# A change to a kernel

A Trainium2 kernel in raw Bass. Each change is traced through the code before it is run; then its result is given, and at the end why.

## The inputs

From the reference program:

~~~python
kernel_name = 'mk_seq_preln_d1_jaxref_r8_3629d3'
~~~

The reference program's inputs, by name, type and shape:

~~~text
L0_attn_x: float32 [8, 512, 128]
L0_attn_norm_w: float32 [128]
L0_attn_W_in: float32 [512, 128]
L0_attn_conv_w: float32 [256, 1, 4]
L0_attn_conv_b: float32 [256]
L0_attn_W_dt: float32 [256, 256]
L0_attn_b_dt: float32 [256]
L0_attn_W_B: float32 [16, 256]
L0_attn_W_C: float32 [16, 256]
L0_attn_A_log: float32 [256, 16]
L0_attn_D_param: float32 [256]
L0_attn_W_out: float32 [128, 256]
L0_attn_residual_scale: float32 []
L0_ffn_Wg: float32 [128, 16]
L0_ffn_w1: float32 [16, 128, 512]
L0_ffn_w2: float32 [16, 512, 128]
~~~

## The kernel

This version passes the check below. Parts that the changes do not touch are left out, as marked.

~~~python
from contextlib import ExitStack
import concourse.bass as bass
from concourse import mybir
ALU = mybir.AluOpType
ACT = mybir.ActivationFunctionType
AX_X = mybir.AxisListType.X
F32 = mybir.dt.float32
BF16 = mybir.dt.bfloat16
I32 = mybir.dt.int32
P = 128
SEG = 10
SLOT = SEG + 1
# ... lines 13 to 23 left out
def at_least(eng, sem, n):
    if isinstance(n, int) and n <= 0:
        return
    eng.wait_ge(sem, n)
def mamba_moe(nc, x, norm_w, W_in, conv_w, conv_b, W_dt, b_dt, W_B, W_C, A_log, D_param, W_out,
# ... lines 29 to 31 left out
    E, _, F = w1.shape
# ... lines 33 to 36 left out
    NWIN = (NSEG + SPW - 1) // SPW
    TILES = B * GRID // P
    TOK = B * T
    NT = TOK // P
    CAP = (TOK + E - 1) // E
    FC = F // P
    CT = CAP // P
# ... lines 44 to 52 left out
    with ExitStack() as ctx:
        def sb(name, shape, dt=F32):
            return ctx.enter_context(nc.sbuf_tensor(name, shape, dt))
        def sem(name):
            return ctx.enter_context(nc.semaphore(name))
# ... lines 58 to 95 left out
        iota_i = sb("iota_i", [P, P], I32)
# ... lines 97 to 114 left out
        bst2 = sb("bst2", [P, TILES, 6])
        mv2 = sb("mv2", [P, TILES, 2])
# ... lines 117 to 131 left out
        ps = ctx.enter_context(nc.psum_tensor("ps", [P, 8, 512], F32))
        CBANK = (3, 4)
        YB, PA, PB = 5, 6, 7
# ... lines 135 to 182 left out
        op_done = sem("op_done"); x1_done = sem("x1_done"); st2_done = sem("st2_done")
        rstd2_done = sem("rstd2_done"); h2_ready = sem("h2_ready"); h2T_done = sem("h2T_done")
        h2T_ready = sem("h2T_ready"); lg_done = sem("lg_done"); lg_ready = sem("lg_ready")
        stat_step = sem("stat_step"); stat2_step = sem("stat2_step")
# ... lines 187 to 194 left out
        def residual(o):
            return (xx, xnb) if o == NWIN - 1 else (xxr, h2b)
        def place_of(S):
            return S // SPW, S % SPW
        dAf = scr[:]
        hf_ = h[:].rearrange("p r c -> p (r c)")
        NS = E * CT
        def take(area, start, *shape):
            n = 1
            for d in shape:
                n *= d
            flat = area[:, start:start + n]
            names = "abcd"[:len(shape)]
            pat = " ".join(names)
# ... lines 209 to 227 stand in the diff
        AHEAD = 6
        xTs, o = take(z, o, 2, CAP)
        hTs, _ = take(hf_, 0, 2, FC, CAP)
        o = 0
        lga, o = take(dAf, o, NT * E)
# ... lines 233 to 260 stand in the diff
        totp = bst2[:].rearrange("p i c -> p (i c)")[:, 0:E]
        sidx = sb("sidx", [P, NS], I32)
        gidx = sb("gidx", [P, NS], I32)
        PRE, SLOTS, GATES = 0, 6, 7
# ... lines 265 to 271 stand in the diff
        tot_ready = sem("tot_ready"); pre_mm = sem("pre_mm"); pre_read = sem("pre_read")
        hi_ready = sem("hi_ready"); lo_ready = sem("lo_ready"); places_in = sem("places_in")
        gtw_done = sem("gtw_done"); slots_done = sem("slots_done"); gates_done = sem("gates_done")
        gs_ready = sem("gs_ready"); idx_ready = sem("idx_ready")
        xeT_done = sem("xeT_done"); xeT_ready = sem("xeT_ready"); up_done = sem("up_done")
        relu_a = sem("relu_a"); relu_b = sem("relu_b"); down_done = sem("down_done")
        fin_made = sem("fin_made"); xxe_ready = sem("xxe_ready")
        def sp_tail(sp):
            sp.dma_start(lga, lg_d.rearrange("(p k) e -> p (k e)", p=P)).then_inc(ld_lg, 16)
# ... lines 281 to 298 left out
        def pool_tail(pool):
            def gather(e):
                at_least(pool, xin_ready, e - WR + 1)
# ... lines 302 to 305 left out
                                            bass.IndirectOffsetOnAxis(ap=gidx[:, i:i + 1], axis=0),
                                            bounds_check=TOK - 1, oob_is_err=False).then_inc(gathered[e % WR], 16)
            def scatter(e):
                for t in range(CT):
                    i = CT * e + t
                    pool.indirect_dma_start(outr, bass.IndirectOffsetOnAxis(ap=sidx[:, i:i + 1], axis=0),
# ... lines 312 to 318 stand in the diff
                gather(e)
            pool.wait_ge(idx_ready, 2)
            for e in range(E):
                pool.wait_ge(fin_made, e + 1)
                scatter(e)
# ... lines 324 to 339 stand in the diff
                act.copy(xTs[:, q, :], ps[:, q, 0:CAP]).then_inc(xeT_ready, 1)
            def relu(e, q):
                act.wait_ge(up_done, 2 * e + 1)
                at_least(act, down_done, e - 1)
                act.activation(hTs[:, q, 0:2].rearrange("p c s -> p (c s)"), ps[:, 2 + 2 * q, :],
                               ACT.Relu).then_inc(relu_a, 1)
            def keep_xx(e, k):
                at_least(act, fin_made, e - WR + 1)
                act.copy(xxe[:, k], xs[:, k, :, DM:2 * DM]).then_inc(xxe_ready, 1)
            def take_in(e, k, loads):
                act.wait_ge(gathered[k], 16 * CT * loads)
                at_least(act, xeT_done, e - 1)
                act.copy(xin[:, k % 2], xs[:, k, :, 0:DM]).then_inc(xin_ready, 1)
# ... lines 353 to 365 left out
            with act.Fori(0, E // WR - 1) as g:
                for k in range(2, WR + 2):
                    turn_in(WR * g + k + 1, (k + 1) % 2)
                    relu(WR * g + k, k % 2)
                    take_in(WR * g + k + 2, (k + 2) % WR, g + 1 + (k + 2) // WR)
                    keep_xx(WR * g + k + 2, (k + 2) % WR)
# ... lines 372 to 417 stand in the diff
            dve.wait_ge(ex_done, 1)
            step(dve.tensor_reduce(se, v3(ex), AX_X, ALU.add))
            step(dve.reciprocal(gw, se))
            for f in range(3):
# ... lines 422 to 428 stand in the diff
                                     op0=ALU.add, op1=ALU.add).then_inc(idx_ready, 1)
            def relu(e, q):
                dve.wait_ge(up_done, 2 * e + 2)
                at_least(dve, down_done, e - 1)
                dve.tensor_scalar(hTs[:, q, 2:4].rearrange("p c s -> p (c s)"), ps[:, 3 + 2 * q, :], 0.0, None,
                                  ALU.max).then_inc(relu_b, 1)
            def take_out(e, k, before):
# ... lines 436 to 438 left out
                for t in range(CT):
                    ins = dve.scalar_tensor_tensor(out=fin[:, k, t, :], in0=ps[:, 6 + k % 2, t * P:(t + 1) * P],
                                                   scalar=gs[:, bass.ds(CT * e + t, 1)], in1=xxe[:, k, t, :],
                                                   op0=ALU.mult, op1=ALU.add)
# ... lines 443 to 445 left out
            dve.tensor_reduce(gs, ps[:, GATES, 0:3 * NS].rearrange("p (f c) -> p c f", c=NS), AX_X,
                              ALU.add).then_inc(gs_ready, 1)
# ... lines 448 to 463 left out
                if e + 2 < E:
                    relu(e + 2, e % 2)
        def pe_tail(pe):
            pe.wait_ge(tot_ready, 1)
            pe.matmul(ps[:, PRE, 0:E], tri[:], tot, start=True, stop=True).then_inc(pre_mm, 1)
# ... lines 469 to 485 stand in the diff
                pe.wait_ge(xin_ready, e + 1)
                at_least(pe, xeT_ready, e - 1)
                for t in range(CT):
                    ins = pe.transpose(ps[:, k, t * P:(t + 1) * P], xin[:, k, t, :], ident[:])
                ins.then_inc(xeT_done, 1)
# ... lines 491 to 541 left out
        def _(sp):
# ... lines 543 to 547 left out
            sp.dma_start(rs[:], residual_scale.unsqueeze(0).to_broadcast([P, 1])).then_inc(ld_small, 16)
# ... lines 549 to 583 left out
            def spread_b(S):
# ... lines 585 to 587 left out
                sp.dma_start(bb[:, S % RING, :], b_d[w, s].rearrange("(o n) c -> o (n c)", o=1)
                             .to_broadcast([P, NST * BS])).then_inc(ld_bb[S % RING], 16)
# ... lines 590 to 595 left out
            def spread_cp(S):
# ... lines 597 to 599 left out
                sp.dma_start(cc4[:, S % RING, :], c_d[w, s].rearrange("(o n) c -> o (n c)", o=1)
                             .to_broadcast([P, NP * BS])).then_inc(ld_cc[S % RING], 16)
# ... lines 602 to 612 left out
            def store_out(o, n):
                sp.wait_ge(h2_ready, o + 1)
                res, nrm2 = residual(o)
# ... lines 616 to 634 left out
            sp.dma_start(b0b[:].rearrange("p n b -> p (n b)"),
                         b0_d.rearrange("(o n) b -> o (n b)", o=1).to_broadcast([P, NST * B])).then_inc(ld_b0, 16)
# ... lines 637 to 670 left out
        def _(pool):
# ... lines 672 to 676 left out
            def ln_pool(v, part):
# ... lines 678 to 682 left out
                def step(ins):
                    n[0] += 1
                    ins.then_inc(ln_small, 1)
                    pool.wait_ge(ln_small, LNK * (v - 1) + n[0])
                if part == 0:
                    step(pool.tensor_tensor(lnp[:, 6:8, :], mv[:, :, 1].unsqueeze(1).to_broadcast([P, 2, TILES]),
                                            eps2[:], ALU.add))
                    step(pool.tensor_tensor(lnp[:, 0, :], lnp[:, 6, :], neghalf_e[:], ALU.pow))
                elif part == 1:
                    step(pool.tensor_tensor(lnp[:, 1, :], lnp[:, 7, :], neghalf_e[:], ALU.pow))
                    step(pool.tensor_tensor(nmean, mv[:, :, 0], minus4[:], ALU.mult))
                else:
                    step(pool.tensor_tensor(lnp[:, 2:4, :], nmean.unsqueeze(1).to_broadcast([P, 2, TILES]),
                                            lnp[:, 0:2, :], ALU.mult))
                    step(pool.tensor_tensor(a1, lnp[:, 0, :], ones4[:], ALU.add))
            def ln_pool_first():
                pool.wait_ge(ln_stat, 1)
                pool.tensor_tensor(lnp[:, 7, :], mv[:, :, 1], eps2[:, 1, :], ALU.add).then_inc(ln_first, 1)
                pool.tensor_tensor(nmean, mv[:, :, 0], minus4[:], ALU.mult).then_inc(ln_first, 1)
# ... lines 702 to 704 left out
                pool.tensor_tensor(lnp[:, 3, :], nmean, lnp[:, 1, :], ALU.mult).then_inc(ln_first, 1)
                pool.tensor_tensor(lnp[:, 6, :], mv[:, :, 1], eps2[:, 0, :], ALU.add).then_inc(ln_first, 1)
# ... lines 707 to 709 left out
                pool.tensor_tensor(lnp[:, 2, :], nmean, lnp[:, 0, :], ALU.mult).then_inc(ln_first, 1)
                pool.tensor_tensor(a1, lnp[:, 0, :], ones4[:], ALU.add).then_inc(ln_first, 1)
            def make_u(v, hf):
# ... lines 713 to 715 left out
                pool.tensor_tensor(u[:, v % 2, hf, :], dtb[:, v % 2, hf, :], xc[:, v % 3, hf, :],
                                   ALU.mult).then_inc(u_done, 1)
            def products(S, halves=range(H)):
# ... lines 719 to 725 left out
                for hf in halves:
                    us = cols(u[:, w % 2], hf)[:, :, SEG * s + 1:SEG * s + 1 + SEG]
                    for n0 in (0, nn):
                        o = hr[:, hf * RH + n0 * B:hf * RH + (n0 + nn) * B, 1:SLOT]
                        pool.tensor_tensor(
                            o.rearrange("p (n b) t -> p n b t", b=B),
                            us.unsqueeze(1).to_broadcast([P, nn, B, SEG]),
                            bb[:, S % RING, n0 * BS:(n0 + nn) * BS].rearrange("p (n b t) -> p n b t", b=B, t=SEG),
                            ALU.mult).then_inc(bm_done, 1)
            def c_last(S):
# ... lines 736 to 741 left out
                pool.tensor_tensor(m, m, cc4[:, S % RING, :].rearrange("p (r t) -> p r t", t=SEG)[:, :, 0:n]
                                   .unsqueeze(1).to_broadcast([P, H, NP * B, n]),
                                   ALU.mult).then_inc(cp_last if S == LS else cp_done, 1)
            def split_c(v):
                pool.wait_ge(cs_ready, v + 1)
                at_least(pool, st_cd, 16 * PARTS * v)
                for part in range(1, PARTS):
                    src = cs[:, part - 1]
                    pool.tensor_tensor(cs[:, part], src, upper_half(src), ALU.subtract).then_inc(cs_split, 1)
                    pool.wait_ge(cs_split, 2 * v + part)
            def root(k):
                pool.wait_ge(s8_ready, k + 1)
                pool.tensor_tensor(nrm8[:], s8[:], guard8[:], ALU.add).then_inc(nrt_done, 1)
                pool.wait_ge(nrt_done, k + 1)
                pool.tensor_tensor(fac8[:], nrm8[:], neghalf_e[0:B, 0:1], ALU.pow).then_inc(rec_done, 1)
            def out_pool(o):
                pool.wait_ge(st2_done, o + 1)
                pool.tensor_tensor(ve2[:], mv2[:, :, 1], eps_ln, ALU.add).then_inc(rstd2_done, 1)
                pool.tensor_tensor(nmean2[:], mv2[:, :, 0], minus4[:], ALU.mult).then_inc(rstd2_done, 1)
                pool.wait_ge(rstd2_done, 4 * o + 1)
                pool.tensor_tensor(rstd2[:], ve2[:], neghalf_e[:], ALU.pow).then_inc(rstd2_done, 1)
                pool.wait_ge(rstd2_done, 4 * o + 3)
                pool.tensor_tensor(nbias2[:], nmean2[:], rstd2[:], ALU.mult).then_inc(rstd2_done, 1)
            pool.wait_ge(const_dve, 1)
            ln_pool_first()
            pool.memset(tri[:], 1.0).then_inc(const_pool, 1)
            pool.wait_ge(const_pool, 3)
            pool.affine_select(out=tri[:], in_=tri[:], compare_op=ALU.is_gt, fill=0.0, base=0,
                               pattern=[[1, P]], channel_multiplier=-1).then_inc(const_pool, 1)
            pool.iota(iota_i[:], [[1, P]], base=0, channel_multiplier=0).then_inc(const_pool, 1)
# ... lines 772 to 777 left out
            root(0)
            products(0, [0])
            make_u(0, 1)
            products(0, [1])
            for S in range(NSEG):
                w, s = place_of(S)
# ... lines 784 to 791 stand in the diff
                    if s == 0 and w > 0:
                        ln_pool(v2, 0)
                    if s == 1:
                        if w == 0:
                            ln_pool(v2, 0)
                    if s == 2:
# ... lines 798 to 801 left out
                if s == 4 and v1 < NWIN:
                    make_u(v1, 0)
                if S + 1 < NSEG:
                    products(S + 1, [0])
                    if s == 3 and 0 <= o < NWIN - 2:
                        out_pool(o)
# ... lines 808 to 813 stand in the diff
        def _(act):
            act.dma_start(win_n, W_in.rearrange("(k p) c -> p k c", p=P)).then_inc(ld_tap, 16)
            act.dma_start(conv_c[:], conv_w.rearrange("(k p) o t -> p k (o t)", p=P)).then_inc(ld_tap, 16)
            act.dma_start(nw[:], norm_w.rearrange("(p o) -> p o", o=1)).then_inc(ld_small, 16)
            act.dma_start(cbh[:], conv_b.rearrange("(k p) -> p k", p=P), allow_slow_non_contiguous=True).then_inc(ld_small, 16)
            act.wait_ge(ld_tap, 32)
            for k in range(TAPS):
                ins = act.activation(nat[:, k, :], win_n[:, 0, :], ACT.Identity, scale=conv_c[:, 0, k:k + 1])
            ins.then_inc(taps_a, 1)
            act.wait_ge(ld_small, 16 * N_SMALL)
            act.activation(asc[:], asc[:], ACT.Tanh, scale=0.1).then_inc(asc_s, 1)
            act.wait_ge(asc_s, 1)
            act.activation(asc[:], asc[:], ACT.Exp, scale=10.0).then_inc(asc_s, 1)
            act.wait_ge(asc_s, 2)
            act.mul(asc[:], asc[:], -1.0 / 16.0).then_inc(asc_s, 1)
            act.activation(rs[:], rs[:], ACT.Tanh, scale=0.5).then_inc(rs_s, 1)
# ... lines 830 to 832 left out
            def evac_xT(v):
                act.wait_ge(xT_done, v + 1)
                at_least(act, g_done, 2 * v)
                act.copy(xnT[:].rearrange("p b t -> p (b t)"), bank(PA)).then_inc(xnT_ready, 1)
            def decay(G):
# ... lines 838 to 841 left out
                elif S == 0:
                    act.wait_ge(tanh_done, 1)
                elif g == 0:
# ... lines 845 to 848 left out
                act.activation(region(G)[:, 0:(r1 - r0) * SLOT].rearrange("p (r c) -> p r c", c=SLOT)[:, :, 1:1 + n],
                               zall[:, r0:r1, SEG * s:SEG * s + n], ACT.Exp, scale=16.0).then_inc(exp_done, 1)
            def square_last(S, part):
# ... lines 852 to 855 left out
                act.activation(sqb[:].rearrange("p (b r) -> p r b", b=B)[:, r0 // B:r1 // B, :],
                               rows(h, S % RING)[:, r0:r1, SEG].rearrange("p (r b) -> p r b", b=B),
                               ACT.Square).then_inc(sq_done, 1)
            def norm_x(v):
                act.wait_ge(ln_small, LNK * v)
                at_least(act, xT_done, v)
                for i in range(TILES):
                    ins = act.activation(xnb[:, i, :], xt[:, i, :], ACT.Identity, scale=lnp[:, 1, i:i + 1],
                                         bias=lnp[:, 3, i:i + 1])
                ins.then_inc(xn_ready, 1)
            def add_norm(v):
                at_least(act, st_xx, 16 * v)
                for i in range(TILES):
                    ins = act.activation(xx[:, i, :], xt[:, i, :], ACT.Identity, scale=lnp[:, 4, i:i + 1],
                                         bias=lnp[:, 2, i:i + 1])
                ins.then_inc(xx_made, 1)
            def silu_x(v, hf):
# ... lines 873 to 876 left out
                src = bankc((PA, PB)[hf])
                act.activation(thx[:, hf, :], src, ACT.Tanh, bias=cbh[:, hf:hf + 1])
                act.activation(xc[:, v % 3, hf, :], src, ACT.Identity, bias=cbh[:, hf:hf + 1]).then_inc(x_read, 1)
# ... lines 880 to 884 left out
            def half_tanh_dt(v, hf):
                at_least(act, u_done, H * (v - 1))
                act.wait_ge(dt_done, 2 * v + hf + 1)
                act.activation(dtb[:, v % 2, hf, :], bankc((PA, PB)[hf]), ACT.Tanh, scale=0.5,
                               bias=bdt[:, hf:hf + 1]).then_inc(dt_read, 1)
            def evac_bc(v):
# ... lines 891 to 895 left out
                act.copy(cs[:, 0].rearrange("p (s b t) -> p b s t", s=SPW, b=B),
# ... lines 897 to 899 left out
                act.copy(bsb[32:32 + NST].rearrange("p s b t -> p b s t"),
                         grp(ps[32:32 + NST, PB, 0:B * COLS])[:, :, 1:COLS]
                         .rearrange("p b (s t) -> p b s t", t=SEG)).then_inc(bsb_ready, 1)
            def log_dt(v):
                act.wait_ge(dt_read, 2 * (v + 1))
                act.activation(dtb[:, v % 2], dtb[:, v % 2], ACT.Ln, scale=-0.5, bias=sgb[:, 0:1]).then_inc(ln_step, 1)
            def clamp_dt(v):
                act.wait_ge(ln_step, v + 1)
                act.activation(dtb[:, v % 2], dtb[:, v % 2], ACT.Tanh, scale=-0.5 / 0.0495,
                               bias=spb[:, 0:1]).then_inc(dt_step, 1)
            def scale_dt(v):
                act.wait_ge(dt_step, 2 * v + 1)
                act.activation(dtb[:, v % 2], dtb[:, v % 2], ACT.Copy, scale=0.0495 / 0.5, bias=0.0505).then_inc(dt_step, 1)
                act.wait_ge(dt_step, 2 * (v + 1))
            def make_h2(o):
                act.wait_ge(rstd2_done, 4 * (o + 1))
                res, nrm2 = residual(o)
# ... lines 917 to 921 left out
                for i in range(TILES):
                    ins = act.activation(nrm2[:, i, :], res[:, i, :], ACT.Identity, scale=rstd2[:, i:i + 1],
                                         bias=nbias2[:, i:i + 1])
                ins.then_inc(h2_ready, 1)
            def evac_h2T(o):
                act.wait_ge(h2T_done, o + 1)
                at_least(act, lg_done, o)
                act.copy(h2T[:].rearrange("p i m -> p (i m)"), bank(PB)).then_inc(h2T_ready, 1)
            def steps_tanh(v, half, k0, k1):
                if v >= NWIN:
                    return
                at_least(act, exp_done, NG * (SPW * (v - 1) + HALF * (half + 1)))
                t0 = half * HALF * SEG
                t1 = t0 + HALF * SEG
                for k in range(k0, k1):
                    hf, n = k // NST, k % NST
                    ins = act.activation(zrow[:, k, :, t0:t1],
                                         dtb[:, v % 2, hf, :].rearrange("p (b c) -> p b c", b=B)[:, :, 1 + t0:1 + t1],
                                         ACT.Tanh, scale=asc[:, hf, n:n + 1])
                if k1 == H * NST:
                    ins.then_inc(tanh_done, 1)
                elif v == 0 and half == 0:
# ... lines 944 to 946 left out
            act.activation(wT[:, 4:8, :].rearrange("p k c -> p (k c)"), bank(1), ACT.Identity,
                           scale=nwh[:, 0:1]).then_inc(w_x1, 1)
            act.wait_ge(wtr_done, 3)
            act.activation(wT[:, 8:10, :].rearrange("p k c -> p (k c)"), ps[:, 2, 0:2 * P], ACT.Identity, scale=nwh[:, 0:1])
            act.copy(wT[:, 10:12, :].rearrange("p k c -> p (k c)"), ps[:, 2, 2 * P:4 * P])
            evac_xT(0)
            act.wait_ge(wtr_done, 4)
            act.copy(wT[:, 12:16, :].rearrange("p k c -> p (k c)"), bank(3)).then_inc(w_rest, 1)
            act.wait_ge(wtr_done, 5)
            act.copy(wT[:, 16:18, :].rearrange("p k c -> p (k c)"), ps[:, 4, 0:2 * P]).then_inc(w_out, 1)
# ... lines 957 to 970 left out
            for S in range(NSEG):
                w, s = place_of(S)
                v1, v2, o = w + 1, w + 2, w - 1
                prep, ln, out_ = v1 < NWIN, v2 < NWIN, o >= 0
# ... lines 975 to 983 left out
                elif s == 1:
# ... lines 985 to 987 left out
                elif s == 2:
# ... lines 989 to 993 left out
                elif s == 3:
# ... lines 995 to 1000 left out
                elif s == 4:
                    if out_:
                        make_h2(o)
                elif s == 5:
# ... lines 1005 to 1009 left out
                elif s == 0:
                    steps_tanh(w, 1, 9, 10)
                elif s == 1:
                    steps_tanh(w, 1, 22, 23)
                elif s == 2:
                    steps_tanh(w, 1, 29, 30)
                elif s == 3:
                    steps_tanh(v1, 0, 1, 3)
                elif s == 4:
                    steps_tanh(v1, 0, 14, 15)
                elif s == 5:
# ... lines 1021 to 1031 left out
                if s == (3 if w == NWIN - 1 else 4) and out_:
# ... lines 1033 to 1038 left out
                elif s == 0:
                    steps_tanh(w, 1, 10, 22)
                elif s == 1:
# ... lines 1042 to 1047 left out
                elif s == 2:
# ... lines 1049 to 1056 left out
                elif s == 3:
                    steps_tanh(v1, 0, 3, 14)
                elif s == 4:
# ... lines 1060 to 1062 left out
                elif s == 5:
# ... lines 1064 to 1068 left out
        def _(dve):
# ... lines 1070 to 1079 left out
            dve.memset(guard8[:], (1e-8 / MAX_NORM) ** 2)
            dve.memset(spb[:], -0.0505 * 0.5 / 0.0495)
            dve.memset(sgb[:], 0.5 + 2.0 ** -24)
            dve.memset(ones_w[:], 1.0)
            dve.memset(ones_b[:], 1.0)
            dve.wait_ge(const_dve, 4)
            dve.memset(bass.AP(tensor=sel[:].tensor, offset=sel[:].offset, ap=[sel[:].ap[0], [B + 1, B]]),
                       1.0 / MAX_NORM ** 2)
            dve.memset(cdg[:], 0.0).then_inc(const_dve, 1)
            def ln_stats(v, src, b6, m2, ready, count, step, done):
                dve.wait_ge(ready, count)
                for i in range(TILES):
                    ins = dve.bn_stats(b6[:, i, :], src[:, i, :])
                ins.then_inc(step, 1)
                dve.wait_ge(step, v + 1)
                dve.memset(pad[:], 0.0)
                for i in range(TILES):
                    ins = dve.bn_aggr(m2[:, i, :], b6[:, i, :])
                ins.then_inc(done, 1)
            def ln_in(v):
                src, ready, count = ((xt, ld_x0, 64), (xxr, ld_x1, 32), (xt, ld_x, 32 * (v - 1)))[min(v, 2)]
                ln_stats(v, src, bst, mv, ready, count, stat_step, ln_stat)
            def norm_x(v):
                src = (xt, xxr)[v]
                if v == 0:
# ... lines 1105 to 1108 left out
                for i in range(TILES):
                    ins = dve.tensor_scalar(xnb[:, i, :], src[:, i, :], lnp[:, 1, i:i + 1], lnp[:, 3, i:i + 1],
                                            ALU.mult, ALU.add)
                ins.then_inc(xn_ready, 1)
            def add_norm(v):
                src = (xt, xxr)[v]
# ... lines 1115 to 1117 left out
                for i in range(TILES):
                    ins = dve.tensor_scalar(xx[:, i, :], src[:, i, :], lnp[:, 4, i:i + 1], lnp[:, 2, i:i + 1],
                                            ALU.mult, ALU.add)
# ... lines 1121 to 1132 left out
            def scale_dt():
                dve.wait_ge(dt_step, 1)
                dve.tensor_scalar(dtb[:, 0], dtb[:, 0], 0.0495 / 0.5, 0.0505, ALU.mult, ALU.add).then_inc(dt_step, 1)
            def make_xc(v, hf):
                dve.wait_ge(x_read, 2 * v + hf + 1)
                dve.scalar_tensor_tensor(out=xc[:, v % 3, hf, :], in0=thx[:, hf, :], scalar=1.0,
                                         in1=xc[:, v % 3, hf, :], op0=ALU.add, op1=ALU.mult).then_inc(xc_ready, 1)
            def make_gate(v, hf):
                dve.wait_ge(tg_done, 2 * v + hf + 1)
                dve.scalar_tensor_tensor(out=sgn[:, v % 2, hf, :], in0=sgn[:, v % 2, hf, :], scalar=1.0,
                                         in1=bankc((PA, PB)[hf]), op0=ALU.add, op1=ALU.mult).then_inc(sg_made, 1)
            def take_norm(k):
                dve.wait_ge(nrm_done, k + 1)
                dve.tensor_reduce(s8[:], ps[0:B, YB, NCOL:NCOL + H * NST], AX_X, ALU.add).then_inc(s8_ready, 1)
            def restart(k, last):
                dve.wait_ge(fac_done, k + 1)
                at_least(dve, y_done, k - RING + 1)
                dve.scalar_tensor_tensor(
                    out=rows(h, k % RING)[:, :, 0].rearrange("p (r b) -> p r b", b=B),
                    in0=ps[:, YB, FCOL:FCOL + B].unsqueeze(1).to_broadcast([P, H * NST, B]), scalar=1.0,
                    in1=last.rearrange("p (r b) -> p r b", b=B), op0=ALU.min, op1=ALU.mult).then_inc(h0_ready, 1)
            def gate_y(S):
# ... lines 1155 to 1159 left out
                dve.tensor_tensor(
# ... lines 1161 to 1163 left out
                    ALU.mult).then_inc(yg_done, 1)
            def scan(S, g):
# ... lines 1166 to 1172 left out
                dve.tensor_tensor_scan(hs, region(G)[:, 0:(r1 - r0) * SLOT], hs, 0.0, ALU.mult, ALU.add).then_inc(gscan, 1)
            def last_step():
# ... lines 1175 to 1177 left out
                for g in range(NG):
# ... lines 1179 to 1181 left out
                    dve.tensor_tensor(sqb[:, r0:r1], hr[:, r0:r1, 0],
                                      region(G)[:, 0:(r1 - r0) * SLOT].rearrange("p (r c) -> p r c", c=SLOT)[:, :, 1],
                                      ALU.mult).then_inc(gscan, 1)
                dve.wait_ge(gscan, NG * NSEG)
                dve.wait_ge(bm_done, 4 * NSEG)
                dve.tensor_tensor(hr[:, :, 1], hr[:, :, 1], sqb[:], ALU.add).then_inc(last_done, 1)
            def last_y():
# ... lines 1189 to 1197 left out
                for hf in range(H):
                    ins = dve.tensor_reduce(yl[:, hf], hr[:, hf, :, 0:n, :], AX_X, ALU.add)
                ins.then_inc(last_done, 1)
                dve.wait_ge(last_done, 2)
                for hf in range(H):
                    ins = dve.scalar_tensor_tensor(out=yl[:, hf], in0=xl[:, hf], scalar=dpar[:, hf:hf + 1], in1=yl[:, hf],
                                                   op0=ALU.mult, op1=ALU.add)
                ins.then_inc(last_done, 1)
                dve.wait_ge(last_done, 3)
                for hf in range(H):
                    ins = dve.tensor_tensor(yg[:, w % 2, hf, :, 3 + SEG * s:3 + SEG * s + n], yl[:, hf], sl[:, hf], ALU.mult)
                ins.then_inc(yg_done, 1)
            def c_mult(S, j, n0, n1):
# ... lines 1211 to 1217 left out
                dve.tensor_tensor(m, m, ps[:, bk, c0:c0 + (n1 - n0) * BS].rearrange("p (r t) -> p r t", t=SEG)[:, :, 0:n]
                                  .unsqueeze(1).to_broadcast([P, H, (n1 - n0) * B, n]),
                                  ALU.mult).then_inc(cm_done, 2 if (n0, n1) == CGRP[j] else 1)
            def add_out(o):
                dve.wait_ge(op_done, o + 1)
                res = residual(o)[0]
                if res is xxr:
                    dve.wait_ge(ld_xx, 16 * (o + 1))
                else:
                    dve.wait_ge(xx_made, NWIN)
                dve.scalar_tensor_tensor(out=res[:].rearrange("p i m -> p (i m)"), in0=bank(PA), scalar=rs[:, 0:1],
                                         in1=res[:].rearrange("p i m -> p (i m)"), op0=ALU.mult,
                                         op1=ALU.add).then_inc(x1_done, 1)
            def out_stats(o):
                ln_stats(o, residual(o)[0], bst2, mv2, x1_done, o + 1, stat2_step, st2_done)
            def evac_lg(o):
                dve.wait_ge(lg_done, o + 1)
                at_least(dve, st_lg, 32 * o)
                bk, c0 = (YB, LCOL) if o < NWIN - 2 else (PB, 0)
                dve.tensor_copy(lgb[:].rearrange("p i e -> p (i e)"), ps[:, bk, c0:c0 + TILES * E]).then_inc(lg_ready, 1)
            dve.wait_ge(const_dve, 2)
            ln_in(0)
            dve.wait_ge(ld_tap, 32)
            for k in range(TAPS):
                ins = dve.tensor_scalar(nat[:, TAPS + k, :], win_n[:, 1, :], conv_c[:, 1, k:k + 1], None, ALU.mult)
            ins.then_inc(taps_v, 1)
            dve.wait_ge(ld_small, 16 * N_SMALL)
            dve.tensor_scalar(nwh[:], nw[:], 0.5 * (1.0 + EPS_RMS) ** -0.5, None, ALU.mult).then_inc(nwh_s, 1)
# ... lines 1246 to 1248 left out
            dve.tensor_scalar(wT[:, 0:4, :].rearrange("p k c -> p (k c)"), bank(0), nwh[:, 0:1], None,
                              ALU.mult).then_inc(w_x0, 1)
# ... lines 1251 to 1253 left out
            dve.tensor_scalar(rs[:], rs[:], 0.25, 0.25, ALU.mult, ALU.add).then_inc(rs_s, 1)
            dve.wait_ge(const_pool, 2)
            for hf in range(H):
                dve.tensor_scalar(diag_d[:, hf, :], ident[:], dpar[:, hf:hf + 1], None, ALU.mult).then_inc(rs_s, 1)
# ... lines 1258 to 1274 left out
            dve.tensor_tensor(u0[:], dtb[:, 0].rearrange("p h (b c) -> p (h b) c", b=B)[:, :, 0],
                              xc[:, 0].rearrange("p h (b c) -> p (h b) c", b=B)[:, :, 0], ALU.mult).then_inc(pre_done, 1)
            dve.wait_ge(pre_done, 1)
            dve.wait_ge(ld_b0, 16)
            for hf in range(H):
                dve.tensor_tensor(rows(h, 2)[:, hf * RH:(hf + 1) * RH, 1].rearrange("p (n b) -> p n b", b=B),
                                  u0[:, hf * B:(hf + 1) * B].unsqueeze(1).to_broadcast([P, NST, B]),
                                  b0b[:], ALU.mult).then_inc(pre_done, 1)
            dve.wait_ge(pre_done, 3)
            h_first = rows(h, 2)[:, :, 1]
            dve.tensor_tensor(sqb[:].rearrange("p (b r) -> p r b", b=B), h_first.rearrange("p (r b) -> p r b", b=B),
                              h_first.rearrange("p (r b) -> p r b", b=B), ALU.mult).then_inc(sq_done, 1)
# ... lines 1287 to 1290 left out
            for S in range(NSEG):
                w, s = place_of(S)
                v1, v2, o = w + 1, w + 2, w - 1
                prep, out_ = v1 < NWIN, o >= 0
                last = S + 1 == NSEG
                if last:
                    last_step()
# ... lines 1298 to 1303 stand in the diff
                if s == 3 and 0 <= o < NWIN - 2:
                    out_stats(o)
                scan(S, 1)
                if S == 0:
                    ln_in(2)
                scan(S, 2)
# ... lines 1310 to 1314 left out
                if s == 5 and out_:
                    evac_lg(o)
                c_mult(S, 0, 0, 4)
                take_norm(S + 1)
                c_mult(S, 0, 4, 6)
                n0 = 6
                if S == 0:
# ... lines 1322 to 1331 stand in the diff
                    ln_in(w + 3)
                elif s == 5 and v2 < NWIN:
                    make_xc(v2, 0)
                else:
                    c_mult(S, 1, 6, 8)
                    n0 = 8
                c_mult(S, 1, n0, CP0)
                restart(S + 1, rows(h, S % RING)[:, :, SEG])
                if S == 0:
                    make_xc(1, 1)
# ... lines 1342 to 1349 stand in the diff
            def turn_w(k, src):
                return pe.transpose(ps[:, k // 4, (k % 4) * P:(k % 4 + 1) * P], src, ident[:])
            def turn_weights():
                pe.wait_ge(taps_a, 1)
                for k in range(4):
                    ins = turn_w(k, nat[:, k, :])
# ... lines 1356 to 1371 left out
            def turn_x(v):
# ... lines 1373 to 1377 left out
                elif v > 1:
# ... lines 1379 to 1382 left out
            def project_x(v, hf, k0=0, k1=TAPS):
                if k0 == 0:
# ... lines 1385 to 1391 left out
                for k in range(k0, k1):
                    ins = pe.matmul(bankc((PA, PB)[hf]), wT[:, hf * TAPS + k, :], xnT[:, :, k:k + COLS],
                                    start=(k == 0), stop=(k == TAPS - 1))
                if k1 == TAPS:
                    ins.then_inc(xh_done, 1)
            def project_gate(v, hf):
                if hf == 0:
                    at_least(pe, x1_done, v - 1)
                    pe.wait_ge(dt_read, 2 * v + 1)
                elif v == 0:
# ... lines 1402 to 1422 left out
            def project_out(o):
                if o == NWIN - 1:
                    pe.wait_ge(yg_done, NSEG)
                    pe.wait_ge(x1_done, o)
                else:
                    pe.wait_ge(yg_done, SPW * (o + 1))
                    if o + 2 < NWIN:
                        pe.wait_ge(dt_read, 2 * (o + 2) + 1)
                    else:
                        pe.wait_ge(sg_made, 2 * (o + 1) + 1)
                for i in range(TILES):
                    for hf in range(H):
                        ins = pe.matmul(ps[:, PA, i * P:(i + 1) * P],
                                        yg[:, o % 2, hf].rearrange("p b t -> p (b t)")[:, i * P:(i + 1) * P],
                                        wT[:, 16 + hf, :], start=(hf == 0), stop=(hf == H - 1))
                ins.then_inc(op_done, 1)
            def turn_h2(o):
                pe.wait_ge(h2_ready, o + 1)
# ... lines 1441 to 1445 left out
                for i in range(TILES):
                    ins = pe.transpose(ps[:, PB, i * P:(i + 1) * P], residual(o)[1][:, i, :], ident[:])
# ... lines 1448 to 1468 left out
            def norm_spread(k):
                pe.wait_ge(rec_done, k + 1)
                pe.matmul(ps[:, YB, FCOL:FCOL + B], fac8[:, 0:1].to_broadcast([B, P]), ident[0:B, 0:B],
# ... lines 1472 to 1526 left out
            for done in (cs_ready, bsb_ready, b0_ready):
                pe.wait_ge(done, 1)
            pe.wait_ge(rs_s, 4)
            for S in range(NSEG):
                w, s = place_of(S)
                v1, v2, o = w + 1, w + 2, w - 1
                prep, ln, out_ = v1 < NWIN, v2 < NWIN, o >= 0
                last = S + 1 == NSEG
                if last:
# ... lines 1536 to 1543 stand in the diff
                    route(o, S)
                if S > 0:
                    sum_y(S - 1)
                spread_c(S, 0)
                if s == 1 or w == NWIN - 1:
                    spread_c(S, 1)
# ... lines 1550 to 1552 left out
                if s == 2 and out_:
                    project_out(o)
                if s == 3 and ln:
                    turn_x(v2)
                if s == 4 and out_:
# ... lines 1558 to 1620 left out
~~~

## The check

Each version is built for the chip and then run in the instruction-level simulator with its race detector on. The run must end, and the outputs must be finite and agree with the reference within bounds. A version can fail by a data race, a semaphore race, a deadlock, NaN or inf, wrong values, a read of memory that it has not written, or a refusal by the build. The simulator fills memory that was never written with NaN and refuses most reads of bytes that still belong to an earlier tile.

## Change 1, to the kernel above

~~~diff
--- before.py
+++ after.py
@@ -209,19 +209,23 @@
             sizes = {c: d for c, d in zip(names, shape)}
             return (flat if len(shape) == 1 else flat.rearrange(f"p ({pat}) -> p {pat}", **sizes)), start + n
         WR = 4
-        LOCH, LOACT = 4, 8
+        LOP = 2
         o = 0
         w1s, o = take(z, o, 2, F)
         w2s, o = take(z, o, 2, FC, DM)
         xin, o = take(z, o, 2, CT, DM)
         ohlo, o = take(z, o, NT * P // 2)
-        ohlo = ohlo.bitcast(BF16).rearrange("p (k c) -> p k c", c=P)
+        ohlo = ohlo.bitcast(BF16).rearrange("p (l k) -> p l k", k=NT)
+        iofull, o = take(z, o, NT * P // 2)
+        iofull = iofull.bitcast(BF16).rearrange("p (l k) -> p l k", k=NT)
+        iot, o = take(z, o, NT * NS // 2)
+        iot = iot.bitcast(BF16).rearrange("p (c k) -> p c k", k=NT)
         ohhi, o = take(z, o, NT * NS // 2)
-        ohhi = ohhi.bitcast(BF16).rearrange("p (k c) -> p k c", c=NS)
+        ohhi = ohhi.bitcast(BF16).rearrange("p (c k) -> p c k", k=NT)
         idw, o = take(z, o, NT * NS)
         idw = idw.bitcast(BF16).rearrange("p (k f c) -> p k f c", f=2, c=NS)
         gtw, o = take(z, o, NT * NS * 3 // 2)
-        gtw = gtw.bitcast(BF16).rearrange("p (k f c) -> p k f c", f=3, c=NS)
+        gtw = gtw.bitcast(BF16).rearrange("p (f c k) -> p f c k", f=3, c=NS)
         xs, o = take(z, o, WR, CT, 2 * DM)
         fin, o = take(z, o, WR, CT, DM)
         xxe, o = take(z, o, WR, CT, DM)
@@ -233,28 +237,30 @@
         em, o = take(dAf, o, NT * E)
         ex, o = take(dAf, o, NT * E)
         cand, o = take(dAf, o, NT * E)
-        ohe, o = take(dAf, o, NT * E)
-        dist = dAf[:, 0:LOACT * P].rearrange("p (k c) -> p k c", c=P)
+        def half(o, n):
+            t, o = take(dAf, o, n // 2)
+            return t.bitcast(BF16), o
+        ohe, o = half(o, NT * E)
+        eq, o = half(o, NT * E)
+        pick, o = half(o, NT * E)
+        iomk, o = half(o, NT * E)
+        iome, o = half(o, NT * E)
         cum, o = take(dAf, o, NT * E)
         keep, o = take(dAf, o, NT * E)
         mx, o = take(dAf, o, NT)
-        im, o = take(dAf, o, NT)
+        im, o = half(o, NT)
         loc, o = take(dAf, o, NT)
         upper, o = take(dAf, o, NT)
-        tile_no, o = take(dAf, o, NT)
-        lo, o = take(dAf, o, NT)
+        tile_no, o = half(o, NT)
+        lo, o = half(o, NT)
         se, o = take(dAf, o, NT)
         gw, o = take(dAf, o, NT)
         part1, o = take(dAf, o, 1)
-        place, o = take(dAf, o, NT)
+        place, o = half(o, NT)
         held, o = take(dAf, o, NS)
         gparts, o = take(dAf, o, 3 * NT // 2)
         gparts = gparts.bitcast(BF16).rearrange("p (f k) -> p f k", f=3)
         iol, o = take(dAf, o, P)
-        iolb, o = take(dAf, o, P // 2)
-        iolb = iolb.bitcast(BF16)
-        iot, o = take(dAf, o, NS)
-        iom, o = take(dAf, o, E)
         empty, o = take(dAf, o, NS)
         gs, o = take(dAf, o, NS)
         tot = bst[:].rearrange("p i c -> p (i c)")[:, 0:E]
@@ -265,7 +271,7 @@
         ld_lg = sem("ld_lg")
         ld_w1 = [sem(f"ld_w1{k}") for k in range(2)]
         ld_w2 = [sem(f"ld_w2{k}") for k in range(2)]
-        xin_ready = sem("xin_ready"); dist_done = sem("dist_done"); lo_act = sem("lo_act")
+        xin_ready = sem("xin_ready"); iol_ready = sem("iol_ready"); full_ready = sem("full_ready")
         gathered = [sem(f"gathered{k}") for k in range(WR)]
         scattered = [sem(f"scattered{k}") for k in range(WR)]
         rt = sem("rt"); em_ready = sem("em_ready"); ex_done = sem("ex_done")
@@ -312,7 +318,8 @@
                                             fin[:, e % WR, t, :], None,
                                             bounds_check=TOK - 1, oob_is_err=False).then_inc(scattered[e % WR], 16)
             pool.wait_ge(hi_ready, 1)
-            pool.tensor_tensor(idw[:, :, 1, :], ohhi, place.unsqueeze(2).to_broadcast([P, NT, NS]), ALU.mult).then_inc(places_in, 1)
+            pool.tensor_tensor(idw[:, :, 1, :].rearrange("p k c -> p c k"), ohhi,
+                               place.unsqueeze(1).to_broadcast([P, NS, NT]), ALU.mult).then_inc(places_in, 1)
             pool.wait_ge(st_x1, 96 * NWIN)
             pool.wait_ge(idx_ready, 1)
             for e in range(AHEAD):
@@ -324,16 +331,12 @@
                 if e + AHEAD < E:
                     gather(e + AHEAD)
         def act_tail(act):
+            act.wait_ge(iol_ready, 1)
+            act.copy(iofull, iol.unsqueeze(2).to_broadcast([P, P, NT])).then_inc(full_ready, 1)
             act.wait_ge(em_ready, 1)
             act.activation(ex, em, ACT.Exp).then_inc(ex_done, 1)
             act.wait_ge(hi_ready, 1)
-            act.activation(idw[:, :, 0, :], ohhi, ACT.Identity, scale=part1).then_inc(hi_ready, 1)
-            act.wait_ge(ex_done, 1)
-            for k in range(LOACT):
-                ins = act.activation(dist[:, k, :], iol, ACT.Square, scale=-1.0, bias=lo[:, NT - LOACT + k:NT - LOACT + k + 1])
-            ins.then_inc(dist_done, 1)
-            act.wait_ge(dist_done, 1)
-            act.activation(ohlo[:, NT - LOACT:NT, :], dist, ACT.Exp, scale=-200.0).then_inc(lo_act, 1)
+            act.activation(idw[:, :, 0, :].rearrange("p k c -> p c k"), ohhi, ACT.Identity, scale=part1).then_inc(hi_ready, 1)
             def turn_in(e, q):
                 act.wait_ge(xeT_done, e + 1)
                 at_least(act, up_done, 2 * (e - 1))
@@ -372,46 +375,53 @@
             turn_in(E - 1, 1)
             relu(E - 2, 0)
             relu(E - 1, 1)
-        def dve_tail(dve):
-            v3 = lambda t: t.rearrange("p (k e) -> p k e", e=E)
-            e3 = lambda t: t.rearrange("p (e k) -> p e k", k=NT)
-            n = [0]
+        def route_step(dve, n):
             def step(ins):
                 n[0] += 1
                 ins.then_inc(rt, 1)
                 dve.wait_ge(rt, n[0])
+            return step
+        def route_consts(dve, n):
+            step = route_step(dve, n)
             dve.tensor_copy(part1, sidx[:, 0:1])
             dve.memset(keep, 1.0)
-            step(dve.tensor_copy(iol, iota_i[:]))
-            dve.tensor_copy(iolb, iol)
-            dve.tensor_scalar(iot, iol[:, 0:NS], float(-NS), None, ALU.add)
-            dve.tensor_scalar(iom, iol[:, 0:E], float(-E), None, ALU.add)
+            dve.tensor_copy(iol, iota_i[:]).then_inc(iol_ready, 1)
+            dve.wait_ge(iol_ready, 1)
+            step(dve.memset(keep.rearrange("p (e k) -> p e k", k=NT)[:, :, 0], 0.0))
+            dve.tensor_scalar(iomk.rearrange("p (k e) -> p k e", e=E), iol[:, 0:E].unsqueeze(1).to_broadcast([P, NT, E]),
+                              float(-E), None, ALU.add)
+            dve.tensor_scalar(iome.rearrange("p (e k) -> p e k", k=NT), iol[:, 0:E].unsqueeze(2).to_broadcast([P, E, NT]),
+                              float(-E), None, ALU.add)
             dve.tensor_copy(place, iol[:, 0:NT])
-            step(dve.memset(e3(keep)[:, :, 0], 0.0))
+            step(dve.tensor_scalar(iot, iol[:, 0:NS].unsqueeze(2).to_broadcast([P, NS, NT]), float(-NS), None, ALU.add))
+        def dve_tail(dve, n):
+            v3 = lambda t: t.rearrange("p (k e) -> p k e", e=E)
+            e3 = lambda t: t.rearrange("p (e k) -> p e k", k=NT)
+            step = route_step(dve, n)
             dve.wait_ge(ld_lg, 16)
             step(dve.tensor_reduce(mx, v3(lga), AX_X, ALU.max))
-            dve.tensor_tensor(v3(em), v3(lga), mx.unsqueeze(2).to_broadcast([P, NT, E]), ALU.subtract).then_inc(em_ready, 1)
-            dve.wait_ge(em_ready, 1)
-            step(dve.scalar_tensor_tensor(out=v3(cand), in0=v3(em), scalar=0.0, in1=iom.unsqueeze(1).to_broadcast([P, NT, E]),
-                                          op0=ALU.is_equal, op1=ALU.mult))
-            step(dve.tensor_reduce(im, v3(cand), AX_X, ALU.min))
-            step(dve.tensor_tensor(e3(ohe), iom.unsqueeze(2).to_broadcast([P, E, NT]),
-                                   im.unsqueeze(1).to_broadcast([P, E, NT]), ALU.is_equal))
+            step(dve.tensor_tensor(v3(eq), v3(lga), mx.unsqueeze(2).to_broadcast([P, NT, E]), ALU.is_equal))
+            step(dve.tensor_tensor(pick, eq, iomk, ALU.mult))
+            step(dve.tensor_reduce(im, v3(pick), AX_X, ALU.min))
+            step(dve.tensor_tensor(e3(ohe), e3(iome), im.unsqueeze(1).to_broadcast([P, E, NT]), ALU.is_equal))
             step(dve.tensor_tensor_scan(cum, keep, ohe, 0.0, ALU.mult, ALU.add))
             dve.tensor_copy(tot, e3(cum)[:, :, NT - 1]).then_inc(tot_ready, 1)
+            dve.tensor_tensor(v3(em), v3(lga), mx.unsqueeze(2).to_broadcast([P, NT, E]), ALU.subtract).then_inc(em_ready, 1)
             dve.wait_ge(pre_mm, 1)
             dve.tensor_scalar(totp, ps[:, PRE, 0:E], -1.0, None, ALU.add).then_inc(pre_read, 1)
             dve.wait_ge(pre_read, 1)
             step(dve.tensor_tensor(e3(cand), e3(cum), totp.unsqueeze(2).to_broadcast([P, E, NT]), ALU.add))
-            step(dve.tensor_tensor(cum, cand, ohe, ALU.mult))
-            step(dve.tensor_reduce(loc, cum.rearrange("p (e k) -> p k e", k=NT), AX_X, ALU.add))
+            step(dve.tensor_tensor(v3(cum).rearrange("p k e -> p e k"), e3(cand), e3(ohe), ALU.mult))
+            step(dve.tensor_reduce(loc, v3(cum), AX_X, ALU.add))
             step(dve.tensor_scalar(upper, loc, float(P), None, ALU.is_ge))
             dve.scalar_tensor_tensor(out=tile_no, in0=im, scalar=float(CT), in1=upper, op0=ALU.mult, op1=ALU.add)
             step(dve.scalar_tensor_tensor(out=lo, in0=upper, scalar=float(-P), in1=loc, op0=ALU.mult, op1=ALU.add))
-            dve.tensor_tensor(ohhi, iot.unsqueeze(1).to_broadcast([P, NT, NS]),
-                              tile_no.unsqueeze(2).to_broadcast([P, NT, NS]), ALU.is_equal).then_inc(hi_ready, 1)
-            for k in range(NT - LOACT):
-                dve.tensor_scalar(ohlo[:, k, :], iolb, lo[:, k:k + 1], None, ALU.is_equal).then_inc(lo_ready, 1)
+            dve.tensor_tensor(ohhi, iot, tile_no.unsqueeze(1).to_broadcast([P, NS, NT]), ALU.is_equal).then_inc(hi_ready, 1)
+            dve.wait_ge(full_ready, 1)
+            for q in range(LOP):
+                k0, k1 = q * NT // LOP, (q + 1) * NT // LOP
+                dve.tensor_tensor(ohlo[:, :, k0:k1], iofull[:, :, k0:k1], lo[:, k0:k1].unsqueeze(1).to_broadcast([P, P, k1 - k0]),
+                                  ALU.is_equal).then_inc(lo_ready, 1)
             dve.wait_ge(slots_done, 1)
             step(dve.tensor_reduce(held, ps[:, SLOTS, 0:2 * NS].rearrange("p (f c) -> p c f", c=NS), AX_X, ALU.add))
             dve.tensor_scalar(gidx[:], held, float(-NT), 0.0, ALU.add, ALU.max).then_inc(idx_ready, 1)
@@ -422,7 +432,7 @@
                 step(dve.tensor_copy(gparts[:, f, :], gw))
                 if f < 2:
                     step(dve.tensor_tensor(gw, gw, gparts[:, f, :], ALU.subtract))
-                dve.tensor_tensor(gtw[:, :, f, :], ohhi, gparts[:, f, :].unsqueeze(2).to_broadcast([P, NT, NS]),
+                dve.tensor_tensor(gtw[:, f], ohhi, gparts[:, f, :].unsqueeze(1).to_broadcast([P, NS, NT]),
                                   ALU.mult).then_inc(gtw_done, 1)
             step(dve.tensor_scalar(empty, held, 0.5, NO_TOKEN, ALU.is_lt, ALU.mult))
             dve.scalar_tensor_tensor(out=sidx[:], in0=held, scalar=float(-NT), in1=empty,
@@ -469,17 +479,15 @@
             pe.wait_ge(hi_ready, 2)
             pe.wait_ge(places_in, 1)
             for k in range(NT):
-                if k % (NT // LOCH) == 0:
-                    pe.wait_ge(lo_ready, min(k + NT // LOCH, NT - LOACT))
-                if k == NT - LOACT:
-                    pe.wait_ge(lo_act, 1)
-                ins = pe.matmul(ps[:, SLOTS, 0:2 * NS], ohlo[:, k, :], idw[:, k].rearrange("p f c -> p (f c)"),
+                if k % (NT // LOP) == 0:
+                    pe.wait_ge(lo_ready, k // (NT // LOP) + 1)
+                ins = pe.matmul(ps[:, SLOTS, 0:2 * NS], ohlo[:, :, k], idw[:, k].rearrange("p f c -> p (f c)"),
                                 start=(k == 0), stop=(k == NT - 1))
             ins.then_inc(slots_done, 1)
             def gates():
                 pe.wait_ge(gtw_done, 3)
                 for k in range(NT):
-                    ins = pe.matmul(ps[:, GATES, 0:3 * NS], ohlo[:, k, :], gtw[:, k].rearrange("p f c -> p (f c)"),
+                    ins = pe.matmul(ps[:, GATES, 0:3 * NS], ohlo[:, :, k], gtw[:, :, :, k].rearrange("p f c -> p (f c)"),
                                     start=(k == 0), stop=(k == NT - 1))
                 ins.then_inc(gates_done, 1)
             def turn(e, k):
@@ -784,8 +792,6 @@
                 v1, v2, o = w + 1, w + 2, w - 1
                 if S > 0:
                     c_last(S - 1)
-                if s == 3 and w == NWIN - 1:
-                    out_pool(o)
                 if s == 5 and v1 < NWIN:
                     make_u(v1, 1)
                 if v2 < NWIN:
@@ -808,6 +814,7 @@
                     products(S + 1, [1])
                     root(S + 1)
             c_last(NSEG - 1)
+            out_pool(NWIN - 2)
             out_pool(NWIN - 1)
             pool_tail(pool)
         @block.scalar
@@ -1298,6 +1305,8 @@
                     c_mult(S, 0, 0, 6)
                     c_mult(S, 1, 6, CP0)
                     last_y()
+                    add_out(o)
+                    out_stats(o)
                     gate_y(S - 1)
                     continue
                 scan(S, 0)
@@ -1322,10 +1331,8 @@
                     make_xc(1, 0)
                 elif s == 0 and prep:
                     make_xc(v1, 1)
-                elif s == 2 and out_:
+                elif s == 2 and out_ and w < NWIN - 1:
                     add_out(o)
-                    if w == NWIN - 1:
-                        out_stats(o)
                 elif s == 3 and prep:
                     make_gate(v1, 1)
                 elif s == 4 and w + 3 < NWIN:
@@ -1342,8 +1349,10 @@
             add_out(NWIN - 1)
             out_stats(NWIN - 1)
             evac_lg(NWIN - 2)
+            steps_of_routing = [0]
+            route_consts(dve, steps_of_routing)
             evac_lg(NWIN - 1)
-            dve_tail(dve)
+            dve_tail(dve, steps_of_routing)
         @block.tensor
         def _(pe):
             pe.wait_ge(const_pool, 2)
@@ -1536,8 +1545,8 @@
                     spread_c(S, 0)
                     spread_c(S, 1)
                     sum_y(S - 1)
+                    project_out(NWIN - 1)
                     turn_h2(o)
-                    project_out(NWIN - 1)
                     route(o, S)
                     continue
                 if s == 5 and out_:
~~~

### Trace

1. Hunks in order.
 - Area z: `ohlo`, `ohhi` and `gtw` become k-innermost. `iofull` and `iot` are added.
 - Area dAf: `dist`, `iolb` and `iom` go; `eq`, `pick`, `iomk`, `iome` come as bf16. `im`, `tile_no`, `lo`, `place` and `ohe` become bf16.
 - Semaphores: `dist_done` and `lo_act` go; `iol_ready` and `full_ready` come.
 - Pool tail: the `idw` slot 1 product has swapped dims.
 - ACT tail: `iofull` copy added, Square/Exp path removed, `idw` slot 0 swapped.
 - DVE tail: split into `route_consts` and `dve_tail`; one-hot made by two `tensor_tensor` calls.
 - PE tail: waits `lo_ready` 1 and 2, strided operands.
 - Pool loop: `out_pool(o)` at s == 3 of the last window goes; `out_pool(NWIN - 2)` stands after `c_last(NSEG - 1)`.
 - DVE loop: `add_out` and `out_stats` of window NWIN-2 move from s == 2 to the last segment, after `last_y()`.
 - DVE end: `route_consts` before `evac_lg(NWIN - 1)`.
 - PE last segment: `project_out(NWIN-1)` now before `turn_h2(o)`.

2. Is bf16 exact for the routing integers? CAP is 256 (`hTs[:, q, 0:2]` fills a 512-column bank), so CT = 2. `im` lies in -E..-1, `tile_no` in -2E..-1, `lo` in 0..127. With E at most 24, because `tot` is cut from 24 columns, all are at most 8-bit integers and exact. `ohe` is 0 or 1, and `cum` and `loc` stay F32. Values hold.

3. Do the layouts agree? `ohe` and `keep` are e-major, and the scan restarts at `keep[:, :, 0]` = 0. `cum` is then written through `v3(cum).rearrange("p k e -> p e k")`, so it is k-major, and `tensor_reduce(loc, v3(cum), ...)` sums over e. That write reads `cand` and `ohe`, not `cum`. The `tot` copy of the old `cum` is done before, since `pre_mm` needs `tot_ready`. `gtw[:, :, :, k]` has steps NS*NT and NT, which merge into one dim. `ohlo[:, :, k]` is one strided dim. Partitions stay in dim 0. Closed.

4. Are the new names written before use? `iol` is written, `iol_ready` rises to 1, and ACT waits for 1 before `iofull`. DVE waits `full_ready` 1 before `ohlo`. `iot`, `iomk`, `iome` and `place` precede a `step` whose wait covers the last of them on the in-order DVE queue. `hi_ready` 1 gates Pool's read of `place`. The `rt` count lives in the shared list, so `route_step` continues it across the two functions. Closed.

5. `lo_ready` by hand: q = 0 covers k below NT/2 and raises it to 1; q = 1 raises it to 2. PE waits 1 at k = 0 and 2 at k = NT/2. `dist_done` and `lo_act` have lost both their increments and waits together. Closed. The capacities of z and scr are in left-out lines, so no space total can be formed.

6. Does the move of `out_stats(NWIN-2)` deadlock? `add_out(NWIN-2)` needs `op_done` NWIN-1, from `project_out(o)` at s == 2, earlier on PE. `project_out(NWIN-1)` needs `yg_done` NSEG, met by `last_y` and `gate_y(S - 1)`, and `x1_done` NWIN-1, given by `add_out(NWIN-2)` just ahead of that gate. `out_pool(NWIN-2)` needs `st2_done` NWIN-1. `turn_h2` then needs ACT's `make_h2`. No cycle in the printed lines; ACT's surroundings are left out.

7. What kept `out_pool(NWIN-1)` away from window NWIN-2's statistics? `mv2`, `ve2`, `nmean2`, `rstd2` and `nbias2` are single buffers. `out_pool(o)` begins with only `pool.wait_ge(st2_done, o + 1)`. `make_h2(o)` on ACT reads `scale=rstd2[:, i:i + 1], bias=nbias2[:, i:i + 1]` after `rstd2_done` 4*(o+1). No Pool wait names `h2_ready`.
 Before the change PE ran `turn_h2(o)` first, and that starts with `pe.wait_ge(h2_ready, o + 1)`. Its increment sits on the last ACT read of window NWIN-2. Then came `project_out(NWIN-1)`, `op_done` NWIN, `add_out(NWIN-1)`, `out_stats(NWIN-1)` and `st2_done` NWIN. Thus Pool's rewrite was ordered after ACT's reads.

8. Now follow the new order. PE issues `project_out(NWIN-1)` with waits `yg_done` NSEG and `x1_done` NWIN-1 only. Both come from DVE, neither after `make_h2(NWIN-2)`. DVE's `add_out(NWIN-1)` waits `op_done` NWIN and `xx_made` NWIN; `ln_stats` waits `x1_done` NWIN and its own `stat2_step`. It raises `st2_done` to NWIN.
 Pool, after `out_pool(NWIN-2)` has raised `rstd2_done` to 4*(NWIN-1), goes straight on: `st2_done` NWIN is met, `rstd2_done` 4*(NWIN-1)+1 is its own, and it writes `rstd2[:]`, then `nbias2[:]`. ACT was released by 4*(NWIN-1) and may be in the TILES activations reading them. No semaphore runs from ACT's reads to Pool's writes. The Trainium skill's overview says that engines run in parallel and synchronise only through semaphores.

9. Could `xx_made` NWIN restore that order? `add_norm`'s last call site is left out. It normalises `xt` for window NWIN-1, and `ln_in(w + 3)` and `turn_x(v2)` work windows ahead, so it belongs to the preparation well before the last segment. That it precedes `make_h2(NWIN-2)` is inferred, not printed.

10. Is `mv2` exposed as well? `out_pool(NWIN-2)` reads `mv2[:, :, 1]` and `mv2[:, :, 0]` on Pool. DVE's `out_stats(NWIN-1)` overwrites `mv2` with `bn_aggr(m2[:, i, :], ...)`. The old order ran Pool's reads, `rstd2_done`, `make_h2`, `h2_ready`, PE, DVE. The chain in step 8 touches neither `rstd2_done` nor `h2_ready`, so this write is unordered with Pool's read too. In the ordinary windows the pair is separated: `out_pool` is reached early, and PE's `turn_h2(o)` precedes the next `project_out`.

11. Does the swap hurt PSUM? `project_out` writes bank PA and `turn_h2` writes PB. `x1_done` NWIN-1 covers DVE's last read of PA. No conflict appears here.

12. Weighing: routing arithmetic, layouts and new semaphores trace clean. The fault is the swapped PE order together with the late `out_pool(NWIN-2)`, which cuts the `h2_ready` link. `mv2` is met first (DVE write against Pool read), then `rstd2` and `nbias2` (Pool write against ACT read). Timing may often keep the values right, but nothing orders the accesses. The forecast is a data race, with unseen ACT lines as the main doubt.

Verdict before the run: it fails with a data race (chance of passing: 24 in 100).

### Result

The version failed with a data race.

~~~text
RaceCondition: Single-core race (core 0)
WRITE(mv2) without proper synchronization with prior op READ(mv2) which is Pool instruction #496, but this WRITE is only synchronized with Pool instructions through #495.
Prior Instruction I-2137 :  PL TensorTensor wait:S[st2_done]>=8 out=[dt.float32@ve2_set:[[4, 128], [1, 4]]] in=[dt.float32@mv2_set+1:[[8, 128], [2, 4]], dt.float32@eps2_set:[[8, 128], [1, 4]]] op=AluOpType.add  update:S[rstd2_done]++1
Current Instruction I-6478 : DVE BNStatsAggregate out=[dt.float32@mv2_set:[[8, 128], [1, 2]]] in=[dt.float32@bst2_set:[[24, 128], [1, 6]]] 
~~~

## Trying a fix

Step 10 found it: I-2137 is Pool's `ve2` read of `mv2` in `out_pool(NWIN - 2)` (`st2_done` 8); I-6478 is DVE's `bn_aggr` in `out_stats(NWIN - 1)`, ordered only through #495. DVE must await `rstd2_done`; for step 8's twin Pool must await `h2_ready`.

~~~diff
--- before.py
+++ after.py
@@ -816,4 +816,5 @@
             c_last(NSEG - 1)
             out_pool(NWIN - 2)
+            pool.wait_ge(h2_ready, NWIN - 1)
             out_pool(NWIN - 1)
             pool_tail(pool)
@@ -1348,4 +1349,5 @@
                     make_xc(1, 1)
             add_out(NWIN - 1)
+            dve.wait_ge(rstd2_done, 4 * (NWIN - 1))
             out_stats(NWIN - 1)
             evac_lg(NWIN - 2)
~~~

DVE's wait for 4 * (NWIN - 1) follows both Pool reads of `mv2`; Pool's wait for NWIN - 1 follows ACT's reads of `rstd2` and `nbias2`. Neither awaited increment needs the last window's statistics, so no printed cycle appears, and later increments come after the waits. The new PE order stays. The main risk is a second race hidden until now, such as the earlier `route_consts` or an overlap in left-out areas. Chance of passing: 77 in 100.

The patched version passed the check.

The pass confirms that the two waits leave no reported race or deadlock; it does not prove the `h2_ready` wait, which no run tested alone, and the patched version was not run on a chip. The patch cures the fault and keeps the new PE order. DVE's wait also holds `bn_stats` and counts all four increments, though the `mv2` reads end with the second; Pool's also holds `ve2` and `nmean2`. That overlap is given up. That 8 belongs to `out_pool(NWIN - 2)` is likely, as NWIN is not printed.

## Why change 1 failed

The rule is the Trainium skill's overview: engines synchronise only through semaphores, and unsynchronised access to one memory is a real hazard. Before the change `turn_h2(o)` stood ahead of `project_out(NWIN-1)`, and its `pe.wait_ge(h2_ready, o + 1)` carried Pool's reads and ACT's `make_h2` through PE to DVE. The late call is the other half of the reported pair. DVE was ordered after Pool through #495, the instruction just before the `ve2` read, which is likely the product of `c_last(NSEG - 1)`. In its old place `out_pool(NWIN - 2)` stood before that product in Pool's order. A chip has no order here either; the run reports the race and shows no wrong value.

The trace in hindsight. The forecast before the first run was right and reached the real cause. Step 10 decided it, and step 12 put `mv2` first, as the message does. Steps 7 and 8 found the cut `h2_ready` link.

One statement has no effect on the verdict but does not hold as written. Step 2 puts `lo` in 0..127, but nothing printed caps `loc`: a token beyond its expert's CAP of 256 has `loc` of 256 or more, `upper` 1 and `lo` of 128 or more. Rounding such a value to bf16 never brings it below 128, so it still matches no column of `iofull`, and the step's conclusion stands.

Step 9 inferred where `add_norm`'s last call stands; the result shows that `xx_made` did not order this `mv2` pair. Step 10's remark on ordinary windows rests on left-out lines for where `turn_h2` is called. Step 5 left the space totals open; the patched version built and passed.

The second fault, Pool rewriting `rstd2` and `nbias2` under ACT's reads, was not reported for the failing version. In the patched version `pool.wait_ge(h2_ready, NWIN - 1)` precedes both writes of the last `out_pool`.

To carry over. When two calls on one engine are swapped, or a reader of a single buffer is moved later, list the waits that came with the old order and check whether the next overwrite of that buffer still follows the last read through semaphores and queue order.
